# A change to a kernel

A Trainium2 kernel in raw Bass. Each change is traced through the code before it is run; then its result is given, and at the end why.

## The inputs

From the reference program:

~~~python
kernel_name = 'mk_perceiver_d2_seqx_r4_f9bd15'
~~~

The reference program's inputs, by name, type and shape:

~~~text
x: float32 [16, 64, 256]
ctx_1024: float32 [16, 256, 256]
L0_xattn_Wv: float32 [256, 256]
L0_xattn_Wk: float32 [256, 256]
L0_xattn_Wq: float32 [256, 256]
L0_xattn_Wo: float32 [256, 256]
L0_xattn_bo: float32 [256]
L0_attn_Wq: float32 [256, 256]
L0_attn_Wk: float32 [256, 256]
L0_attn_Wv: float32 [256, 256]
L0_attn_Wgamma: float32 [256, 16]
L0_attn_Wf1: float32 [256, 16]
L0_attn_Wf2: float32 [16, 256]
L0_attn_Wog1: float32 [256, 16]
L0_attn_Wog2: float32 [16, 256]
L0_attn_norm_w: float32 [256]
L0_attn_Wo: float32 [256, 256]
L0_ffn_wq: float32 [256, 256]
L0_ffn_bq: float32 [256]
L0_ffn_wk: float32 [256, 256]
L0_ffn_bk: float32 [256]
L0_ffn_wv: float32 [256, 256]
L0_ffn_bv: float32 [256]
L0_ffn_wo: float32 [256, 256]
L0_ffn_bo: float32 [256]
L0_ffn_ln1_g: float32 [256]
L0_ffn_ln1_b: float32 [256]
L0_ffn_ln2_g: float32 [256]
L0_ffn_ln2_b: float32 [256]
L0_ffn_wr: float32 [256, 8]
L0_ffn_w1: float32 [8, 256, 1024]
L0_ffn_b1: float32 [8, 1024]
L0_ffn_w2: float32 [8, 1024, 256]
L0_ffn_b2: float32 [8, 256]
L1_xattn_w_proj: float32 [256, 256]
L1_xattn_b_proj: float32 [256]
L1_attn_W_DQ: float32 [256, 64]
L1_attn_W_UQ: float32 [64, 256]
L1_attn_W_QR: float32 [64, 128]
L1_attn_W_DKV: float32 [256, 64]
L1_attn_W_UK: float32 [64, 256]
L1_attn_W_UV: float32 [64, 256]
L1_attn_W_KR: float32 [256, 8]
L1_attn_W_O: float32 [256, 256]
L1_ffn_W_base: float32 [256, 256]
L1_ffn_b_base: float32 [256]
L1_ffn_W_enc: float32 [8, 256, 64]
L1_ffn_b_enc: float32 [8, 64]
L1_ffn_W_dec: float32 [8, 64, 256]
L1_ffn_b_dec: float32 [8, 256]
L1_ffn_W_down: float32 [8, 256, 64]
L1_ffn_b_down: float32 [8, 64]
L1_ffn_W_up: float32 [8, 64, 256]
L1_ffn_b_up: float32 [8, 256]
L1_ffn_connected_idx: int32 [8]
~~~

## The kernel

This version passes the check below. Parts that the changes do not touch are left out, as marked.

~~~python
from contextlib import ExitStack
import concourse.bass as bass
from concourse import mybir
ALU = mybir.AluOpType
ACT = mybir.ActivationFunctionType
F32 = mybir.dt.float32
BF16 = mybir.dt.bfloat16
I32 = mybir.dt.int32
U32 = mybir.dt.uint32
AX = mybir.AxisListType
P = 128
B = 16
T = 64
S = 256
D = 256
H = 16
HD = D // H
KD = D // P
TOK = B * T
NT = TOK // P
HH = H // KD
VA = HD + 1
EPS = 1e-5
ONE = 1
FP32_EPS = 2.0 ** -23
DROPOUT = 0.2
class Scope:
# ... lines 28 to 30 left out
    def __init__(self, nc, stage):
        self.nc, self.stage, self.stack, self.sems = nc, stage, ExitStack(), []
# ... lines 33 to 38 left out
    def sb(self, name, shape, dtype=F32):
        return self.stack.enter_context(self.nc.sbuf_tensor(f"{self.stage}_{name}", shape, dtype))
    def ps(self, name, shape, dtype=F32):
        return self.stack.enter_context(self.nc.psum_tensor(f"{self.stage}_{name}", shape, dtype))
    def sem(self, name):
        self.sems.append(Scope.pool.pop(0))
        return self.sems[-1]
    def gather_sem(self, name):
        return Scope.whole.enter_context(self.nc.semaphore(f"{self.stage}_{name}"))
    def block(self):
        ended, Scope.ended = Scope.ended, []
# ... lines 50 to 56 left out
        for sem in ended:
# ... lines 58 to 60 left out
POOL = 96
def start_semaphores(nc, stack):
    Scope.pool, Scope.ended = [stack.enter_context(nc.semaphore(f"pooled{i}")) for i in range(POOL)], []
    Scope.whole = stack
    for sem in Scope.pool:
        nc.gpsimd.sem_inc(sem, ONE)
class Steps:
    def __init__(self, eng, sem, start=0):
        self.eng, self.sem, self.start, self.n = eng, sem, start, 0
    def link(self, ins):
        ins.then_inc(self.sem, 1)
# ... lines 72 to 78 stand in the diff
        self.std = sc.sb(f"{name}_std", [P, NT])
        self.rstd = sc.sb(f"{name}_rstd", [P, NT])
        self.ring = NT if keep is not None else 4
# ... lines 82 to 88 stand in the diff
    def variances(self, dve, g):
        for t in (2 * g, 2 * g + 1):
            dve.wait_ge(self.moments_ready, ONE + t + 1)
            self.nc.vector.bn_aggr(self.meanvar[:, t, :], self.parts[:, t, :]).then_inc(self.var_ready, 1)
    def roots(self, act, g):
        act.wait_ge(self.var_ready, ONE + 2 * g + 2)
        self.nc.scalar.activation(self.std[:, 2 * g:2 * g + 2], self.meanvar[:, 2 * g:2 * g + 2, 1], ACT.Sqrt, bias=self.eps[:, 0:1]).then_inc(self.std_ready, 1)
    def inverses(self, dve, g):
        dve.wait_ge(self.std_ready, ONE + g + 1)
        self.nc.vector.reciprocal(self.rstd[:, 2 * g:2 * g + 2], self.std[:, 2 * g:2 * g + 2]).then_inc(self.rstd_ready, 1)
    def scale(self, dve, t):
# ... lines 100 to 103 left out
    def turn(self, pe, t):
# ... lines 105 to 110 left out
    def take(self, act, t):
        act.wait_ge(self.turned, ONE + t + 1)
        cols = slice(t * P, (t + 1) * P)
        if self.gain is None:
            ins = self.nc.scalar.activation(self.xnT[:, :, cols], self.turned_ps[t % 2][:, 0:KD, :], ACT.Copy)
# ... lines 116 to 119 left out
def norm_project_stage(nc, stage, src, eps, ident, xnT, jobs=(), N=512, gain=None, shift=None, keep=None):
    per, chunks, RING = N // P, TOK // N, 4
    with Scope(nc, stage) as sc:
        normed = Normed(nc, sc, "x", src, eps, ident, xnT, gain, shift, keep)
# ... lines 124 to 174 left out
def recurrence_projections_stage(nc, stage, X, eps, ident, xnT, W, rows, r, low_f, low_g, gate):
    N = 512
    RING = 4
    same_head = rows["same_head"]
    with Scope(nc, stage) as sc:
        normed = Normed(nc, sc, "x", X, eps, ident, xnT)
# ... lines 181 to 262 left out
                        mm = nc.tensor.matmul(out[:, :], rows["R_Wf2"][:, m * P:(m + 1) * P], low_f[:, cols(c)], start=True, stop=True)
# ... lines 264 to 267 left out
                            mm = nc.tensor.matmul(out[:, i * D:(i + 1) * D], low_g[:, t * P:(t + 1) * P], rows["R_Wog2"][:, :], start=True, stop=True)
# ... lines 269 to 312 left out
        normed = Normed(nc, sc, "g", gated, eps, ident, sc.sb("outT", [P, KD, TOK]), gain)
        h_ps = [sc.ps(f"h_ps{i}", [T, 4, B // 2, HD]) for i in range(3)]
        y_ps = [sc.ps(f"y_ps{i}", [P, 2, D]) for i in range(2)]
        h_mm, h_taken, y_mm, y_added = (sc.sem(n) for n in ("h_mm", "h_taken", "y_mm", "y_added"))
# ... lines 317 to 384 left out
def attention_inputs_stage(nc, stage, X, Y, eps, ident, xnT, gain, shift, wq, bq, wk, bk, wv, bv, ones, par, QT, keys, vblk):
    N = 512
# ... lines 387 to 389 left out
        y_ps = [sc.ps(f"y_ps{j}", [P, 2, D]) for j in range(2)]
        qk_ps = [sc.ps(f"qk_ps{j}", [P, N]) for j in range(4)]
        zeroed, y_mm, y_taken, k_mm, k_taken, q_mm, q_taken = (sc.sem(n) for n in ("zeroed", "y_mm", "y_taken", "k_mm", "k_taken", "q_mm", "q_taken"))
        with sc.block() as block:
            @block.gpsimd
            def _(pool):
                nc.gpsimd.memset(vblk[:, :, :, :], 0.0).then_inc(zeroed, 1)
# ... lines 397 to 486 left out
        RING = 4
# ... lines 488 to 521 left out
        update = sc.ps("update", [P, KD, B, HD])
        cleared, par_ready, v_ready, o_mm, o_taken = (sc.sem(n) for n in ("cleared", "par_ready", "v_ready", "o_mm", "o_taken"))
# ... lines 524 to 651 left out
            def _(pool):
                nc.gpsimd.memset(tile, value).then_inc(filled, 1)
def context_attention_stage(nc, stage, X, QT, par_q, own, ident, ctxT_d, ctx_d, WkT, WvT, WoT, bo, ones):
    NB = 3
    projected = WkT is not None
    with Scope(nc, stage) as sc:
# ... lines 658 to 660 left out
        vals = [sc.sb(f"vals{j}", [P, 2, 2, 8, 32]) for j in range(2)]
# ... lines 662 to 693 left out
        place = {what: u for u, (what, _) in enumerate(uses)}
        def bank(what):
            return w_ps[place[what] % 3]
        with sc.block() as block:
# ... lines 698 to 854 left out
            def _(dve):
# ... lines 856 to 875 left out
                for n in range(B):
# ... lines 877 to 880 left out
                    for r in range(4):
                        if r == 1 and n % 2 == 0 and n > 0:
                            add(n // 2 - 1)
                        if r not in on_act:
# ... lines 885 to 891 stand in the diff
    with Scope(nc, stage) as sc:
        top = sc.sb("top", [P, 4, 8])
        den = [sc.sb(f"den{j}", [P, 4, 8]) for j in range(2)]
        rden = [sc.sb(f"rden{j}", [P, 4, 8]) for j in range(2)]
        shifted = [sc.sb(f"shifted{r}", [P, 8, T]) for r in range(4)]
# ... lines 897 to 913 left out
        with sc.block() as block:
            @block.tensor
            def _(pe):
# ... lines 917 to 963 left out
                for u in range(NU):
# ... lines 965 to 967 left out
                        transposes(u, n)
                    if u >= 1:
# ... lines 970 to 977 stand in the diff
                        nc.gpsimd.tensor_tensor(of_bank(u, r), of_bank(u, r), rden[u % 2][:, r, :].unsqueeze(2).to_broadcast([P, 8, T]), ALU.mult).then_inc(p_ready, 1)
            @block.scalar
            def _(act):
                def exps(u, r):
# ... lines 982 to 984 left out
                    nc.scalar.activation(of_bank(u, r), shifted[r][:, :, :], ACT.Exp, scale=scale).then_inc(exp_done, 1)
# ... lines 986 to 1050 left out
                add(NU - 1)
E = 8
CAP = 256
# ... lines 1054 to 1061 stand in the diff
        chosen = sc.sb("chosen", [P, NT, 2])
# ... lines 1063 to 1127 stand in the diff
                step.link(nc.vector.tensor_tensor(top2[:, :, :], top2[:, :, :], part[:, :].unsqueeze(2).to_broadcast([P, NT, 2]), ALU.mult))
                step.link(nc.vector.tensor_tensor(top2[:, :, :], top2[:, :, :], fits[:, :, :], ALU.mult))
                step.link(nc.vector.tensor_tensor(part[:, :], top2[:, :, 0], top2[:, :, 1], ALU.add))
# ... lines 1131 to 1264 stand in the diff
        y_mm, y_act, y_dve = sc.sem("y_mm"), sc.sem("y_act"), sc.sem("y_dve")
        def take(copy, i, e, done):
            for b in range(2):
                copy(vblk[e * T:(e + 1) * T, 4 * i + b:4 * i + 4:2, :, e * HD:(e + 1) * HD],
                     y_ps[i][b * T:(b + 1) * T, :, :].rearrange("p t (h e d) -> p t h e d", h=HH, e=2)[:, :, :, e, :]).then_inc(done, 1)
        with sc.block() as block:
            @block.tensor
            def _(pe):
                for t in range(NT):
                    nc.tensor.matmul(y_ps[t // 2][:, t % 2, :], srcT[:, t * P:(t + 1) * P], weights[:, :], start=True, stop=True).then_inc(y_mm, 1)
            @block.scalar
            def _(act):
                for i in range(NT // 2):
                    act.wait_ge(y_mm, ONE + 2 * i + 2)
                    take(lambda out, y: nc.scalar.activation(out, y, ACT.Copy), i, 0, y_act)
            @block.vector
            def _(dve):
                for i in range(NT // 2):
                    dve.wait_ge(y_act, ONE + 2 * i + 2)
                    take(nc.vector.tensor_copy, i, 1, y_dve)
# ... lines 1285 to 1291 left out
        dve_step, pool_step, kr_ready = sc.sem("dve_step"), sc.sem("pool_step"), sc.sem("kr_ready")
# ... lines 1293 to 1305 left out
            def _(pool):
                nc.gpsimd.tensor_tensor(batches(KR_swap[:, :]), batches(KR_swap[:, :]), over_positions(sin), ALU.mult).then_inc(pool_step, 1)
                for g in range(G4):
                    nc.gpsimd.tensor_tensor(batches(Q_swap[:, g, :]), batches(Q_swap[:, g, :]), over_positions(sin), ALU.mult).then_inc(pool_step, 1)
NA = 8
R = 64
N2 = NA // 2
def losses_stage(nc, stage, xnT, encT, w_dec, b_dec, loss):
    N = 512
    work = [(n, m, c) for n2 in range(N2) for m in range(KD) for c in range(TOK // N) for n in (2 * n2, 2 * n2 + 1)]
    RING = 4
# ... lines 1317 to 1356 left out
        chosen = sc.sb("chosen", [P, B])
# ... lines 1358 to 1360 left out
        l_mm, dve_step = sc.sem("l_mm"), sc.sem("dve_step")
# ... lines 1362 to 1367 left out
            def _(pe):
                nc.tensor.matmul(l_ps[:, :, :, :], ones[:, :], loss[:, :, :, :], start=True, stop=True).then_inc(l_mm, 1)
# ... lines 1370 to 1395 left out
def adapted_stage(nc, stage, X, xnT, midT, pick_rows, bias, w_base, w_up, ident, outT, out_d):
    N = 512
# ... lines 1398 to 1403 left out
            def _(pool):
                for j in range(N2):
                    mid = midT[:, j, :].rearrange("p (b t) -> p b t", b=B)
                    nc.gpsimd.tensor_tensor(mid, mid, pick_rows[:, j, :].unsqueeze(2).to_broadcast([P, B, T]), ALU.mult).then_inc(picked, 1)
# ... lines 1408 to 1436 left out
def model(nc, d, out):
    with Scope(nc, "all") as sc:
        X = sc.sb("X", [P, NT, D])
        ident = sc.sb("ident", [P, P])
        par4, par16 = (sc.sb(n, [P, 2]) for n in ("par4", "par16"))
        own = sc.sb("own", [P, 2, 2 * HD])
        eps = sc.sb("eps", [P, 1])
        ones = sc.sb("ones", [P, P])
        xnT = sc.sb("xnT", [P, KD, TOK])
        QT = sc.sb("QT", [P, KD, TOK])
        C_WoT = sc.sb("C_WoT", [P, KD, D])
        C_bo = sc.sb("C_bo", [1, D])
        expert_ids = sc.sb("expert_ids", [P, E])
# ... lines 1450 to 1462 stand in the diff
            @block.sync
# ... lines 1464 to 1476 stand in the diff
                nc.vector.memset(eps[:, :], EPS).then_inc(cst, 1)
                nc.vector.memset(ones[:, :], 1.0).then_inc(cst, 1)
                nc.vector.memset(all_ones[:, :], 1.0).then_inc(cst, 1)
        def dump(X=X):
            stored = sc.sem("stored")
            with sc.block() as block:
                @block.sync
                def _(sp):
                    sp.dma_start(out.rearrange("(t p) d -> p t d", p=P), X[:, :, :]).then_inc(stored, 16)
                    sp.wait_ge(stored, ONE + 16)
# ... lines 1487 to 1501 left out
            return dump()
        with Scope(nc, "ffn") as fs:
            Y = fs.sb("Y", [P, NT, D])
# ... lines 1505 to 1525 stand in the diff
        norm_project_stage(nc, "n7", X, eps, ident, xnT)
        context_attention_stage(nc, "a2", X, xnT, par4, own, ident, d["ctxT"], d["ctx"], None, None, C_WoT, C_bo, ones)
        if STOP == 4:
            return dump()
        with Scope(nc, "mla") as ms:
            def weight(name, shape):
# ... lines 1532 to 1538 left out
            vals = ms.sb("vals", [P, B, HH, 2 * HD])
# ... lines 1540 to 1550 left out
        with Scope(nc, "ada") as fs:
# ... lines 1552 to 1560 left out
            bias = fs.sb("bias", [P, KD, B])
# ... lines 1562 to 1568 left out
STOP = 6
def kernel(**inputs):
# ... lines 1571 to 1575 left out
    a = {
# ... lines 1577 to 1582 left out
        "A_bo": f["L0_xattn_bo"].reshape(1, D),
        "same_head": (p[:, None] // HD == p // HD).astype(np.float32), "head_of": (p[:, None] // HD == np.arange(HH)).astype(np.float32),
        "diag": (p[:, None] % HD == np.arange(HD)).astype(np.float32),
# ... lines 1586 to 1592 stand in the diff
        "B_bv": f["L0_ffn_bv"].reshape(1, D), "B_bo": f["L0_ffn_bo"].reshape(1, D),
        "R_gain": f["L0_attn_norm_w"].reshape(KD, P).T,
        "C_WoT": f["L1_xattn_w_proj"].T, "C_bo": f["L1_xattn_b_proj"].reshape(1, D),
# ... lines 1596 to 1635 left out
~~~

## The check

Each version is built for the chip and then run in the instruction-level simulator with its race detector on. The run must end, and the outputs must be finite and agree with the reference within bounds. A version can fail by a data race, a semaphore race, a deadlock, NaN or inf, wrong values, a read of memory that it has not written, or a refusal by the build. The simulator fills memory that was never written with NaN and refuses most reads of bytes that still belong to an earlier tile.

## Change 1, to the kernel above

~~~diff
--- before.py
+++ after.py
@@ -72,7 +72,7 @@
         self.n += 1
         self.eng.wait_ge(self.sem, ONE + self.start + self.n)
 class Normed:
-    def __init__(self, nc, sc, name, src, eps, ident=None, xnT=None, gain=None, shift=None, keep=None):
+    def __init__(self, nc, sc, name, src, eps, ident=None, xnT=None, gain=None, shift=None, keep=None, turned_ps=None):
         self.nc, self.src, self.eps, self.ident, self.xnT, self.gain, self.shift = nc, src, eps, ident, xnT, gain, shift
         self.parts = sc.sb(f"{name}_parts", [P, NT, 6])
         self.meanvar = sc.sb(f"{name}_meanvar", [P, NT, 2])
@@ -82,7 +82,7 @@
         self.rows = keep if keep is not None else sc.sb(f"{name}_rows", [P, self.ring, D])
         self.moments_ready, self.var_ready, self.std_ready, self.rstd_ready, self.scaled = (sc.sem(f"{name}_{n}") for n in ("moments_ready", "var_ready", "std_ready", "rstd_ready", "scaled"))
         if xnT is not None:
-            self.turned_ps = [sc.ps(f"{name}_turned{j}", [P, 2 * KD, P]) for j in range(2)]
+            self.turned_ps = turned_ps if turned_ps is not None else [sc.ps(f"{name}_turned{j}", [P, 2 * KD, P]) for j in range(2)]
             self.turned, self.taken = sc.sem(f"{name}_turned"), sc.sem(f"{name}_taken")
     def moments(self, dve, t):
         self.nc.vector.bn_stats(self.parts[:, t, :], self.src[:, t, :]).then_inc(self.moments_ready, 1)
@@ -885,7 +885,7 @@
                             take_transposed(n, r)
                 heads(NT - 1)
                 add(NT - 1)
-def batch_attention_stage(nc, stage, X, QT, KT, vblk, ident, WoT, bo, ones, limit=None, scale=1.0):
+def batch_attention_stage(nc, stage, X, QT, KT, vblk, ident, WoT, bo, ones, limit=None, scale=1.0, clear=None):
     NU = NT // 2
     single = limit is not None
     G = 4 if single else KD
@@ -970,8 +970,18 @@
                         output(u - 1)
                     values(u)
                 output(NU - 1)
+            if clear is not None:
+                zeros, rows_d, cleared = clear
+                zeros_ready = sc.sem("zeros_ready")
+                @block.sync
+                def _(sp):
+                    sp.wait_ge(zeros_ready, ONE + 1)
+                    for e in range(E):
+                        sp.dma_start(rows_d[e * CAP:(e + 1) * CAP, :].rearrange("(c p) d -> p c d", p=P), zeros[:, :].rearrange("p (c d) -> p c d", c=CAP // P)).then_inc(cleared, 16)
             @block.gpsimd
             def _(pool):
+                if clear is not None:
+                    nc.gpsimd.memset(zeros[:, :], 0.0).then_inc(zeros_ready, 1)
                 for u in range(NU):
                     for r in range(4):
                         pool.wait_ge(rden_ready, ONE + 4 * u + r + 1)
@@ -1054,8 +1064,17 @@
 FF = 1024
 KF = FF // P
 ROWS = E * CAP
-def routing_stage(nc, stage, hT, wr, upto, all_ones, expert_ids, slot, slot_kept, weight):
+def moe_stage(nc, stage, X, Y, xn, eps, ident, xnT, gain, shift, wr, upto, all_ones, expert_ids, slot, slot_kept, weight, cleared, buf_d, y_d, w1_d, w2_d, w1, w2, w1_in, w2_in, b1, b2):
+    NH = KF // 2
+    RING = 4
     with Scope(nc, stage) as sc:
+        xt_ps = [sc.ps(f"xt_ps{j}", [P, KD, CAP]) for j in range(2)]
+        h_ps = [sc.ps(f"h_ps{j}", [P, 2, CAP]) for j in range(4)]
+        y_ps = [sc.ps(f"y_ps{j}", [P, 2, D]) for j in range(2)]
+        normed = Normed(nc, sc, "x", Y, eps, ident, xnT, gain, shift, xn, turned_ps=[bank[:, :, :].rearrange("p k (c t) -> p (k c) t", t=P) for bank in y_ps])
+        logit_ps = [bank[:, 0, 0:2 * E].rearrange("p (t e) -> p t e", e=E) for bank in h_ps[0:2]]
+        count_ps = [bank[:, 0, 0:4 * E].rearrange("p (t c e) -> p t c e", c=2, e=E) for bank in h_ps[2:4]]
+        total_ps = xt_ps[0][:, 0, 0:E]
         logits = sc.sb("logits", [P, NT, E])
         best = sc.sb("best", [P, NT, 8])
         best_id = sc.sb("best_id", [P, NT, 8], U32)
@@ -1063,65 +1082,87 @@
         onehot = sc.sb("onehot", [P, NT, 2, E])
         onehot16 = sc.sb("onehot16", [P, NT, 2, E], BF16)
         count = sc.sb("count", [P, NT, 2, E])
-        place = sc.sb("place", [P, NT, 2])
-        fits = sc.sb("fits", [P, NT, 2])
-        shifted = sc.sb("shifted", [P, NT, E])
-        expd = sc.sb("expd", [P, NT, E])
+        place, over, row, top2, fits = (sc.sb(n, [P, NT, 2]) for n in ("place", "over", "row", "top2", "fits"))
+        firsts = sc.sb("firsts", [P, NT])
+        shifted, expd = (sc.sb(n, [P, NT, E]) for n in ("shifted", "expd"))
         part = sc.sb("part", [P, NT])
-        top2 = sc.sb("top2", [P, NT, 2])
-        row = sc.sb("row", [P, NT, 2])
-        logit_ps = sc.ps("logit_ps", [P, NT, E])
-        count_ps = sc.ps("count_ps", [P, NT, 2, E])
-        total_ps = sc.ps("total_ps", [P, E])
-        logits_mm, onehot_ready, count_mm, shift_ready, exp_ready, dve_step = (sc.sem(n) for n in ("logits_mm", "onehot_ready", "count_mm", "shift_ready", "exp_ready", "dve_step"))
+        rows = [sc.sb(f"rows{j}", [P, 2, D]) for j in range(2)]
+        rowsT = [sc.sb(f"rowsT{j}", [P, KD, CAP]) for j in range(2)]
+        hidden = [sc.sb(f"hidden{j}", [P, KF, CAP]) for j in range(2)]
+        y = [sc.sb(f"y{j}", [P, 2, D]) for j in range(2)]
+        got = [sc.sb(f"got{i}", [P, D]) for i in range(RING)]
+        got_in = [sc.gather_sem(f"got_in{i}") for i in range(RING)]
+        scattered = sc.gather_sem("scattered")
+        rows_in = [sc.sem(f"rows_in{j}") for j in range(2)]
+        y_out = [sc.sem(f"y_out{j}") for j in range(2)]
+        (logits_mm, logits_read, onehot_ready, count_mm, count_read, chain, kept_ready, shift_ready, exp_ready, x_summed, b2_ready, used) = (sc.sem(n) for n in (
+            "logits_mm", "logits_read", "onehot_ready", "count_mm", "count_read", "chain", "kept_ready", "shift_ready", "exp_ready", "x_summed", "b2_ready", "used"))
+        xt_mm, xt_ready, h_mm, h_ready, y_mm, y_ready = (sc.sem(n) for n in ("xt_mm", "xt_ready", "h_mm", "h_ready", "y_mm", "y_ready"))
+        def expert_rows(d, e, c0, c1):
+            return d.rearrange("(e c p) d -> p (e c) d", p=P, e=E)[:, 2 * e + c0:2 * e + c1, :]
+        def parts(e):
+            return [slice(0, 2)] if e + 1 < E else [slice(0, 1), slice(1, 2)]
+        def y_bank(e, c):
+            return xt_ps[0][:, 0:1, :] if e + 1 == E and c.start == 1 else y_ps[e % 2][:, c, :]
         with sc.block() as block:
-            @block.tensor
-            def _(pe):
-                for t in range(NT):
-                    for k in range(KD):
-                        mm = nc.tensor.matmul(logit_ps[:, t, :], hT[:, k, t * P:(t + 1) * P], wr[:, k, :], start=(k == 0), stop=(k == KD - 1))
-                mm.then_inc(logits_mm, 1)
-                pe.wait_ge(onehot_ready, ONE + 1)
-                for t in range(NT):
-                    for before in range(t + 1):
-                        nc.tensor.matmul(count_ps[:, t, :, :], upto[:, :] if before == t else all_ones[:, :], onehot16[:, before, :, :], start=(before == 0), stop=(before == t))
-                for t in range(NT):
-                    mm = nc.tensor.matmul(total_ps[:, :], all_ones[:, :], onehot16[:, t, 0, :], start=(t == 0), stop=(t == NT - 1))
-                mm.then_inc(count_mm, 1)
-            @block.scalar
-            def _(act):
-                act.wait_ge(shift_ready, ONE + 1)
-                nc.scalar.activation(expd[:, :, :], shifted[:, :, :], ACT.Exp).then_inc(exp_ready, 1)
-                nc.scalar.activation(top2[:, :, :], top2[:, :, :], ACT.Exp).then_inc(exp_ready, 1)
             @block.vector
             def _(dve):
-                step = Steps(dve, dve_step)
-                dve.wait_ge(logits_mm, ONE + 1)
-                step.link(nc.vector.tensor_copy(logits[:, :, :], logit_ps[:, :, :]))
-                for t in range(NT):
-                    ins = nc.vector.max(best[:, t, :], logits[:, t, :])
-                step.link(ins)
-                for t in range(NT):
-                    ins = nc.vector.max_index(best_id[:, t, :], best[:, t, :], logits[:, t, :])
-                step.link(ins)
-                step.link(nc.vector.tensor_copy(chosen[:, :, :], best_id[:, :, 0:2]))
-                step.link(nc.vector.tensor_tensor(onehot[:, :, :, :], chosen[:, :, :].unsqueeze(3).to_broadcast([P, NT, 2, E]),
-                                                  expert_ids[:, :].unsqueeze(1).unsqueeze(1).to_broadcast([P, NT, 2, E]), ALU.is_equal))
-                nc.vector.tensor_copy(onehot16[:, :, :, :], onehot[:, :, :, :]).then_inc(onehot_ready, 1)
-                step.link(nc.vector.tensor_tensor(top2[:, :, :], best[:, :, 0:2], best[:, :, 0:1].to_broadcast([P, NT, 2]), ALU.subtract))
+                step = Steps(dve, chain)
+                def choices(g):
+                    ts = slice(2 * g, 2 * g + 2)
+                    dve.wait_ge(logits_mm, ONE + 2 * g + 2)
+                    nc.vector.tensor_copy(logits[:, ts, :], logit_ps[g % 2]).then_inc(logits_read, 1)
+                    dve.wait_ge(logits_read, ONE + g + 1)
+                    for t in (2 * g, 2 * g + 1):
+                        ins = nc.vector.max(best[:, t, :], logits[:, t, :])
+                    step.link(ins)
+                    for t in (2 * g, 2 * g + 1):
+                        ins = nc.vector.max_index(best_id[:, t, :], best[:, t, :], logits[:, t, :])
+                    step.link(ins)
+                    step.link(nc.vector.tensor_copy(chosen[:, ts, :], best_id[:, ts, 0:2]))
+                    ids = expert_ids[:, :].unsqueeze(1).unsqueeze(1).to_broadcast([P, 2, 2, E])
+                    step.link(nc.vector.tensor_tensor(onehot[:, ts, :, :], chosen[:, ts, :].unsqueeze(3).to_broadcast([P, 2, 2, E]), ids, ALU.is_equal))
+                    nc.vector.tensor_copy(onehot16[:, ts, :, :], onehot[:, ts, :, :]).then_inc(onehot_ready, 1)
+                def rows_of(ts, c):
+                    step.link(nc.vector.scalar_tensor_tensor(row[:, ts, c], chosen[:, ts, c], float(CAP), place[:, ts, c], ALU.mult, ALU.add))
+                    step.link(nc.vector.tensor_scalar(over[:, ts, c], place[:, ts, c], CAP + 0.5, 2.0 * ROWS, ALU.is_gt, ALU.mult))
+                    nc.vector.scalar_tensor_tensor(slot_kept[:, ts, c], row[:, ts, c], -1.0, over[:, ts, c], ALU.add, ALU.add).then_inc(kept_ready, 1)
+                def first_places(g):
+                    ts = slice(2 * g, 2 * g + 2)
+                    dve.wait_ge(count_mm, ONE + g + 1)
+                    nc.vector.tensor_tensor(count[:, ts, :, :], count_ps[g % 2], onehot[:, ts, :, :], ALU.mult).then_inc(count_read, 1)
+                    dve.wait_ge(count_read, ONE + g + 1)
+                    step.link(nc.vector.tensor_reduce(place[:, ts, :], count[:, ts, :, :], AX.X, ALU.add))
+                    rows_of(ts, 0)
+                for g in range(NT // 2 + 1):
+                    if g < NT // 2:
+                        normed.moments(dve, 2 * g)
+                        normed.moments(dve, 2 * g + 1)
+                    if g >= 1:
+                        normed.inverses(dve, g - 1)
+                    if g < NT // 2:
+                        normed.variances(dve, g)
+                    if g >= 1:
+                        normed.scale(dve, 2 * g - 2)
+                        normed.scale(dve, 2 * g - 1)
+                    if g >= 2:
+                        choices(g - 2)
+                    if g >= 3:
+                        first_places(g - 3)
+                choices(3)
+                first_places(2)
+                first_places(3)
+                every = slice(0, NT)
+                dve.wait_ge(count_mm, ONE + NT // 2 + 1)
+                step.link(nc.vector.tensor_tensor(count[:, :, 1, :], onehot[:, :, 1, :], total_ps.unsqueeze(1).to_broadcast([P, NT, E]), ALU.mult))
+                step.link(nc.vector.tensor_reduce(firsts[:, :], count[:, :, 1, :], AX.X, ALU.add))
+                step.link(nc.vector.tensor_tensor(place[:, :, 1], place[:, :, 1], firsts[:, :], ALU.add))
+                rows_of(every, 1)
+                nc.vector.tensor_tensor(top2[:, :, :], best[:, :, 0:2], best[:, :, 0:1].to_broadcast([P, NT, 2]), ALU.subtract).then_inc(shift_ready, 1)
                 nc.vector.tensor_tensor(shifted[:, :, :], logits[:, :, :], best[:, :, 0:1].to_broadcast([P, NT, E]), ALU.subtract).then_inc(shift_ready, 1)
-                dve.wait_ge(count_mm, ONE + 1)
-                step.link(nc.vector.tensor_copy(count[:, :, :, :], count_ps[:, :, :, :]))
-                step.link(nc.vector.tensor_tensor(count[:, :, 1, :], count[:, :, 1, :], total_ps[:, :].unsqueeze(1).to_broadcast([P, NT, E]), ALU.add))
-                step.link(nc.vector.tensor_tensor(count[:, :, :, :], count[:, :, :, :], onehot[:, :, :, :], ALU.mult))
-                step.link(nc.vector.tensor_reduce(place[:, :, :], count[:, :, :, :], AX.X, ALU.add))
                 step.link(nc.vector.tensor_scalar(fits[:, :, :], place[:, :, :], CAP + 0.5, None, ALU.is_lt))
                 step.link(nc.vector.tensor_scalar(place[:, :, :], place[:, :, :], float(CAP), -1.0, ALU.min, ALU.add))
-                step.link(nc.vector.scalar_tensor_tensor(row[:, :, :], chosen[:, :, :], float(CAP), place[:, :, :], ALU.mult, ALU.add))
-                step.link(nc.vector.tensor_copy(slot[:, :, :], row[:, :, :]))
-                step.link(nc.vector.scalar_tensor_tensor(row[:, :, :], fits[:, :, :], -2.0 * ROWS, row[:, :, :], ALU.mult, ALU.add))
-                step.link(nc.vector.tensor_scalar(row[:, :, :], row[:, :, :], 2.0 * ROWS, None, ALU.add))
-                step.link(nc.vector.tensor_copy(slot_kept[:, :, :], row[:, :, :]))
+                step.link(nc.vector.scalar_tensor_tensor(slot[:, :, :], chosen[:, :, :], float(CAP), place[:, :, :], ALU.mult, ALU.add))
                 dve.wait_ge(exp_ready, ONE + 2)
                 step.link(nc.vector.tensor_reduce(part[:, :], expd[:, :, :], AX.X, ALU.add))
                 step.link(nc.vector.reciprocal(part[:, :], part[:, :]))
@@ -1131,134 +1172,181 @@
                 step.link(nc.vector.tensor_scalar(part[:, :], part[:, :], FP32_EPS, None, ALU.max))
                 step.link(nc.vector.reciprocal(part[:, :], part[:, :]))
                 step.link(nc.vector.tensor_tensor(weight[:, :, :], top2[:, :, :], part[:, :].unsqueeze(2).to_broadcast([P, NT, 2]), ALU.mult))
-def scatter_stage(nc, stage, xn, slot_kept, zeros, buf_d):
-    with Scope(nc, stage) as sc:
-        cleared, scattered = sc.sem("cleared"), sc.gather_sem("scattered")
-        with sc.block() as block:
-            @block.sync
-            def _(sp):
+                def hide(e):
+                    if e >= 2:
+                        dve.wait_ge(y_mm, ONE + 2 * (e - 1))
+                    for i in range(NH):
+                        dve.wait_ge(h_mm, ONE + NH * e + i + 1)
+                        for f in range(2):
+                            ins = nc.vector.tensor_scalar(hidden[e % 2][:, 2 * i + f, :], h_ps[i][:, f, :], b1[:, e, 2 * i + f:2 * i + f + 1], 0.0, ALU.add, ALU.max)
+                        ins.then_inc(h_ready, 1)
+                def finish_rows(e):
+                    for c in parts(e):
+                        dve.wait_ge(y_mm, ONE + 2 * e + c.stop)
+                        if e == 0:
+                            dve.wait_ge(b2_ready, ONE + 1)
+                        if e >= 2 and c.start == 0:
+                            dve.wait_ge(y_out[e % 2], ONE + 16 * (e // 2))
+                        nc.vector.scalar_tensor_tensor(y[e % 2][:, c, :], y_bank(e, c), 1.0 - DROPOUT, b2[:, e:e + 1, :].to_broadcast([P, c.stop - c.start, D]), ALU.mult, ALU.add).then_inc(y_ready, 1)
+                hide(0)
                 for e in range(E):
-                    sp.dma_start(buf_d[e * CAP:(e + 1) * CAP, :].rearrange("(c p) d -> p c d", p=P), zeros[:, :].rearrange("p (c d) -> p c d", c=CAP // P)).then_inc(cleared, 16)
+                    if e + 1 < E:
+                        hide(e + 1)
+                    finish_rows(e)
+                for n in range(2 * NT):
+                    dve.wait_ge(got_in[n % RING], 16 * (n // RING + 1))
+                    if n == 0:
+                        dve.wait_ge(x_summed, ONE + NT)
+                    else:
+                        dve.wait_ge(used, ONE + n)
+                    nc.vector.scalar_tensor_tensor(X[:, n // 2, :], got[n % RING][:, :], weight[:, n // 2, n % 2:n % 2 + 1], X[:, n // 2, :], ALU.mult, ALU.add).then_inc(used, 1)
             @block.gpsimd
             def _(pool):
-                pool.wait_ge(cleared, ONE + 16 * E)
+                def scatter(t, c):
+                    nc.gpsimd.indirect_dma_start(out=buf_d, out_offset=bass.IndirectOffsetOnAxis(ap=slot_kept[:, t, c:c + 1], axis=0), in_=xn[:, t, :], in_offset=None,
+                                                 bounds_check=ROWS - 1, oob_is_err=False).then_inc(scattered, 16)
+                pool.wait_ge(*cleared)
                 for t in range(NT):
-                    for c in range(2):
-                        nc.gpsimd.indirect_dma_start(out=buf_d, out_offset=bass.IndirectOffsetOnAxis(ap=slot_kept[:, t, c:c + 1], axis=0), in_=xn[:, t, :], in_offset=None,
-                                                     bounds_check=ROWS - 1, oob_is_err=False).then_inc(scattered, 16)
-                pool.wait_ge(scattered, 16 * 2 * NT)
-def experts_stage(nc, stage, w1_d, w2_d, buf_d, y_d, w1, w2, w_in, b1, b2, ones, gain, shift, ident):
-    with Scope(nc, stage) as sc:
-        rows = [sc.sb(f"rows{j}", [P, 2, D]) for j in range(2)]
-        rowsT = [sc.sb(f"rowsT{j}", [P, KD, CAP]) for j in range(2)]
-        hidden = [sc.sb(f"hidden{j}", [P, KF, CAP]) for j in range(2)]
-        y = [sc.sb(f"y{j}", [P, 2, D]) for j in range(2)]
-        xt_ps = [sc.ps(f"xt_ps{j}", [P, KD, CAP]) for j in range(2)]
-        h_ps = [sc.ps(f"h_ps{j}", [P, 2, CAP]) for j in range(4)]
-        y_ps = [sc.ps(f"y_ps{j}", [P, 2, D]) for j in range(2)]
-        rows_in = [sc.sem(f"rows_in{j}") for j in range(2)]
-        y_out = [sc.sem(f"y_out{j}") for j in range(2)]
-        xt_mm, xt_ready, h_mm, h_ready, y_mm, y_ready = (sc.sem(n) for n in ("xt_mm", "xt_ready", "h_mm", "h_ready", "y_mm", "y_ready"))
-        NH = KF // 2
-        with sc.block() as block:
-            @block.sync
-            def _(sp):
-                def load_rows(e2, j):
-                    sp.dma_start(rows[j][:, :, :], buf_d.rearrange("(e c p) d -> p (e c) d", p=P, e=E)[:, bass.ds(e2, 2), :]).then_inc(rows_in[j], 16)
-                load_rows(0, 0)
-                load_rows(2, 1)
-                with sp.Fori(1, E // 2) as two:
-                    for j in range(2):
-                        e = sp.snap(2 * two + j)
-                        e2 = sp.snap(2 * e)
-                        sp.wait_ge(xt_mm, ONE + e - 1)
-                        load_rows(e2, j)
-                        sp.wait_ge(h_mm, ONE + NH * (e - 1))
-                        sp.dma_start(w1[j][:, :, :], w1_d[bass.ds(e, 1), :, :].rearrange("e (k p) f -> p (e k) f", p=P)).then_inc(w_in[j], 16)
-                        sp.wait_ge(y_mm, ONE + e - 1)
-                        sp.dma_start(w2[j][:, :, :], w2_d[bass.ds(e, 1), :, :].rearrange("e (k p) f -> p (e k) f", p=P)).then_inc(w_in[j], 16)
-            @block.tensor
-            def _(pe):
-                with pe.Fori(0, E // 2) as two:
-                    def turn_rows(j):
-                        pe.wait_ge(rows_in[j], ONE + 16 * two + 16)
-                        pe.wait_ge(xt_ready, ONE + 2 * two)
-                        for k in range(KD):
-                            for c in range(2):
-                                mm = nc.tensor.transpose(xt_ps[j][:, k, c * P:(c + 1) * P], rows[j][:, c, k * P:(k + 1) * P], ident[:, :])
-                        mm.then_inc(xt_mm, 1)
-                    def first_layer(j):
-                        pe.wait_ge(w_in[j], 32 * two + 32)
-                        pe.wait_ge(xt_ready, ONE + 2 * two + j + 1)
-                        for i in range(NH):
-                            pe.wait_ge(h_ready, ONE + NH * (2 * two + j))
-                            for f in range(2):
-                                for k in range(KD):
-                                    mm = nc.tensor.matmul(h_ps[i][:, f, :], w1[j][:, k, (2 * i + f) * P:(2 * i + f + 1) * P], rowsT[j][:, k, :], start=(k == 0), stop=(k == KD - 1))
-                            mm.then_inc(h_mm, 1)
-                    def second_layer(j):
-                        pe.wait_ge(h_ready, ONE + NH * (2 * two + j + 1))
-                        pe.wait_ge(y_ready, ONE + 2 * two)
-                        for c in range(2):
-                            for f in range(KF):
-                                nc.tensor.matmul(y_ps[j][:, c, :], hidden[j][:, f, c * P:(c + 1) * P], w2[j][:, f, :], start=(f == 0), stop=False)
-                            mm = nc.tensor.matmul(y_ps[j][:, c, :], ones[0:1, :], b2[0:1, bass.ds(2 * two + j, 1), :], start=False, stop=True)
-                        mm.then_inc(y_mm, 1)
-                    turn_rows(0)
-                    first_layer(0)
-                    turn_rows(1)
-                    second_layer(0)
-                    first_layer(1)
-                    second_layer(1)
-            @block.scalar
-            def _(act):
-                with act.Fori(0, E // 2) as two:
-                    for j in range(2):
-                        act.wait_ge(xt_mm, ONE + 2 * two + j + 1)
-                        act.wait_ge(h_mm, ONE + NH * 2 * two)
-                        for k in range(KD):
-                            ins = nc.scalar.activation(rowsT[j][:, k, :], xt_ps[j][:, k, :], ACT.Identity, scale=gain[:, k:k + 1], bias=shift[:, k:k + 1])
-                        ins.then_inc(xt_ready, 1)
-                    for j in range(2):
-                        act.wait_ge(y_ready, ONE + 2 * two + j + 1)
-                        act.dma_start(y_d.rearrange("(e c p) d -> p (e c) d", p=P, e=E)[:, bass.ds(4 * two + 2 * j, 2), :], y[j][:, :, :]).then_inc(y_out[j], 16)
+                    pool.wait_ge(kept_ready, ONE + t // 2 + 1)
+                    scatter(t, 0)
+                pool.wait_ge(kept_ready, ONE + NT // 2 + 1)
+                for t in range(NT):
+                    scatter(t, 1)
+                nc.gpsimd.tensor_scalar(b2[:, :, :], b2[:, :, :], 1.0 - DROPOUT, None, ALU.mult).then_inc(b2_ready, 1)
+                for t in range(NT):
+                    nc.gpsimd.tensor_tensor(X[:, t, :], X[:, t, :], Y[:, t, :], ALU.add).then_inc(x_summed, 1)
                 for j in range(2):
-                    act.wait_ge(y_out[j], ONE + 16 * (E // 2))
-            @block.vector
-            def _(dve):
-                with dve.Fori(0, E // 2) as two:
-                    for j in range(2):
-                        dve.wait_ge(y_mm, ONE + 2 * two)
-                        for i in range(NH):
-                            dve.wait_ge(h_mm, ONE + NH * (2 * two + j) + i + 1)
-                            for f in range(2):
-                                ins = nc.vector.tensor_scalar(hidden[j][:, 2 * i + f, :], h_ps[i][:, f, :], b1[:, bass.ds(2 * two + j, 1), 2 * i + f], 0.0, ALU.add, ALU.max)
-                            ins.then_inc(h_ready, 1)
-                        dve.wait_ge(y_mm, ONE + 2 * two + j + 1)
-                        dve.wait_ge(y_out[j], ONE + 16 * two)
-                        nc.vector.tensor_scalar(y[j][:, :, :], y_ps[j][:, :, :], 1.0 - DROPOUT, None, ALU.mult).then_inc(y_ready, 1)
-def combine_stage(nc, stage, X, Y, y_d, slot, weight):
-    RING = 4
-    with Scope(nc, stage) as sc:
-        got = [sc.sb(f"got{i}", [P, D]) for i in range(RING)]
-        got_in = [sc.gather_sem(f"got_in{i}") for i in range(RING)]
-        used, dve_step = sc.sem("used"), sc.sem("dve_step")
-        with sc.block() as block:
-            @block.gpsimd
-            def _(pool):
+                    pool.wait_ge(y_out[j], ONE + 16 * (E // 2 + j))
                 for n in range(2 * NT):
                     if n >= RING:
                         pool.wait_ge(used, ONE + n - RING + 1)
                     nc.gpsimd.indirect_dma_start(out=got[n % RING][:, :], out_offset=None, in_=y_d,
                                                  in_offset=bass.IndirectOffsetOnAxis(ap=slot[:, n // 2, n % 2:n % 2 + 1], axis=0)).then_inc(got_in[n % RING], 16)
-            @block.vector
-            def _(dve):
-                step = Steps(dve, dve_step)
-                step.link(nc.vector.tensor_tensor(X[:, :, :], X[:, :, :], Y[:, :, :], ALU.add))
-                for n in range(2 * NT):
-                    dve.wait_ge(got_in[n % RING], 16 * (n // RING + 1))
-                    dve.wait_ge(used, ONE + n)
-                    nc.vector.scalar_tensor_tensor(X[:, n // 2, :], got[n % RING][:, :], weight[:, n // 2, n % 2:n % 2 + 1], X[:, n // 2, :], ALU.mult, ALU.add).then_inc(used, 1)
+            @block.tensor
+            def _(pe):
+                def logits(t):
+                    pe.wait_ge(normed.taken, ONE + t + 1)
+                    if t % 2 == 0 and t >= 4:
+                        pe.wait_ge(logits_read, ONE + t // 2 - 1)
+                    for k in range(KD):
+                        mm = nc.tensor.matmul(logit_ps[t // 2 % 2][:, t % 2, :], xnT[:, k, t * P:(t + 1) * P], wr[:, k, :], start=(k == 0), stop=(k == KD - 1))
+                    mm.then_inc(logits_mm, 1)
+                def counts(g):
+                    pe.wait_ge(onehot_ready, ONE + g + 1)
+                    if g >= 2:
+                        pe.wait_ge(count_read, ONE + g - 1)
+                    for t in (2 * g, 2 * g + 1):
+                        for other in range(t + 1):
+                            mm = nc.tensor.matmul(count_ps[g % 2][:, t % 2, :, :], upto[:, :] if other == t else all_ones[:, :], onehot16[:, other, :, :], start=(other == 0), stop=(other == t))
+                    mm.then_inc(count_mm, 1)
+                def totals():
+                    for t in range(NT):
+                        mm = nc.tensor.matmul(total_ps, all_ones[:, :], onehot16[:, t, 0, :], start=(t == 0), stop=(t == NT - 1))
+                    mm.then_inc(count_mm, 1)
+                def turn_rows(e):
+                    j = e % 2
+                    pe.wait_ge(rows_in[j], ONE + 16 * (e // 2 + 1))
+                    if e >= 2:
+                        pe.wait_ge(xt_ready, ONE + e - 1)
+                    for k in range(KD):
+                        for c in range(2):
+                            mm = nc.tensor.transpose(xt_ps[j][:, k, c * P:(c + 1) * P], rows[j][:, c, k * P:(k + 1) * P], ident[:, :])
+                    mm.then_inc(xt_mm, 1)
+                def first_layer(e):
+                    j = e % 2
+                    pe.wait_ge(w1_in[j], 16 * (e // 2 + 1))
+                    pe.wait_ge(xt_ready, ONE + e + 1)
+                    for i in range(NH):
+                        if e >= 1:
+                            pe.wait_ge(h_ready, ONE + NH * (e - 1) + i + 1)
+                        for f in range(2):
+                            for k in range(KD):
+                                mm = nc.tensor.matmul(h_ps[i][:, f, :], w1[j][:, k, (2 * i + f) * P:(2 * i + f + 1) * P], rowsT[j][:, k, :], start=(k == 0), stop=(k == KD - 1))
+                        mm.then_inc(h_mm, 1)
+                def second_layer(e, c):
+                    j = e % 2
+                    if c == 0:
+                        pe.wait_ge(w2_in[j], 16 * (e // 2 + 1))
+                        pe.wait_ge(h_ready, ONE + NH * (e + 1))
+                        if e >= 2:
+                            pe.wait_ge(y_ready, ONE + e - 1)
+                    for f in range(KF):
+                        mm = nc.tensor.matmul(y_bank(e, slice(c, c + 1))[:, 0, :], hidden[j][:, f, c * P:(c + 1) * P], w2[j][:, f, :], start=(f == 0), stop=(f == KF - 1))
+                    mm.then_inc(y_mm, 1)
+                normed.turn(pe, 0)
+                normed.turn(pe, 1)
+                for t in range(NT):
+                    logits(t)
+                    if t + 2 < NT:
+                        normed.turn(pe, t + 2)
+                    if t >= 3 and t % 2 == 1:
+                        counts(t // 2 - 1)
+                counts(3)
+                totals()
+                turn_rows(0)
+                turn_rows(1)
+                first_layer(0)
+                for e in range(E):
+                    if e + 1 < E:
+                        first_layer(e + 1)
+                    second_layer(e, 0)
+                    if e + 2 < E:
+                        turn_rows(e + 2)
+                    second_layer(e, 1)
+            @block.scalar
+            def _(act):
+                def take_rows(e):
+                    j = e % 2
+                    act.wait_ge(xt_mm, ONE + e + 1)
+                    if e >= 2:
+                        act.wait_ge(h_mm, ONE + NH * (e - 1))
+                    for k in range(KD):
+                        ins = nc.scalar.activation(rowsT[j][:, k, :], xt_ps[j][:, k, :], ACT.Identity, scale=gain[:, k:k + 1], bias=shift[:, k:k + 1])
+                    ins.then_inc(xt_ready, 1)
+                def store_rows(e):
+                    for c in parts(e):
+                        act.wait_ge(y_ready, ONE + e + c.start + 1)
+                        act.dma_start(expert_rows(y_d, e, c.start, c.stop), y[e % 2][:, c, :]).then_inc(y_out[e % 2], 16)
+                for g in range(NT // 2):
+                    normed.roots(act, g)
+                    if g >= 1:
+                        normed.take(act, 2 * g - 2)
+                        normed.take(act, 2 * g - 1)
+                normed.take(act, NT - 2)
+                normed.take(act, NT - 1)
+                act.wait_ge(shift_ready, ONE + 2)
+                nc.scalar.activation(expd[:, :, :], shifted[:, :, :], ACT.Exp).then_inc(exp_ready, 1)
+                nc.scalar.activation(top2[:, :, :], top2[:, :, :], ACT.Exp).then_inc(exp_ready, 1)
+                take_rows(0)
+                take_rows(1)
+                for e in range(E):
+                    if e + 2 < E:
+                        take_rows(e + 2)
+                    store_rows(e)
+            @block.sync
+            def _(sp):
+                def load_rows(e):
+                    if e >= 2:
+                        sp.wait_ge(xt_mm, ONE + e - 1)
+                    sp.dma_start(rows[e % 2][:, :, :], expert_rows(buf_d, e, 0, 2)).then_inc(rows_in[e % 2], 16)
+                def load_first(e):
+                    sp.wait_ge(h_mm, ONE + NH * (e - 1))
+                    sp.dma_start(w1[e % 2][:, :, :], w1_d[e].rearrange("(k p) f -> p k f", p=P)).then_inc(w1_in[e % 2], 16)
+                def load_second(e):
+                    sp.wait_ge(y_mm, ONE + 2 * (e - 1))
+                    sp.dma_start(w2[e % 2][:, :, :], w2_d[e].rearrange("(k p) f -> p k f", p=P)).then_inc(w2_in[e % 2], 16)
+                sp.wait_ge(scattered, 16 * 2 * NT)
+                load_rows(0)
+                load_rows(1)
+                load_rows(2)
+                load_first(2)
+                load_rows(3)
+                load_first(3)
+                for e in range(2, E):
+                    load_second(e)
+                    if e + 2 < E:
+                        load_rows(e + 2)
+                        load_first(e + 2)
 def value_blocks_stage(nc, stage, srcT, weights, vblk):
     with Scope(nc, stage) as sc:
         y_ps = [sc.ps(f"y_ps{i}", [P, 2, D]) for i in range(NT // 2)]
@@ -1450,13 +1538,14 @@
         l0 = sc.stack.enter_context(Scope(nc, "l0"))
         names = ["A_WkT", "A_WvT", "A_WqT", "A_WoT", "R_Wq", "R_Wk", "R_Wv", "R_Wg", "R_Wo", "R_Wf1", "R_Wog1", "B_Wq", "B_Wk", "B_Wv", "B_Wo", "B_wr"]
         W = {n: l0.sb(n, [P, KD, d[n].shape[1]]) for n in names}
-        rows = {n: l0.sb(n, list(d[n].shape)) for n in ["A_bo", "R_Wf2", "R_Wog2", "R_gain", "same_head", "head_of", "diag", "B_g1", "B_s1", "B_g2", "B_s2", "B_bq", "B_bk", "B_bv", "B_bo", "B_b2"]}
+        rows = {n: l0.sb(n, list(d[n].shape)) for n in ["A_bo", "R_Wf2", "R_Wog2", "R_gain", "same_head", "head_of", "diag", "B_g1", "B_s1", "B_g2", "B_s2", "B_bq", "B_bk", "B_bv", "B_bo"]}
         upto = l0.sb("upto", [P, P], BF16)
         all_ones = l0.sb("all_ones", [P, P], BF16)
         b1 = l0.sb("b1", [P, E, KF])
+        b2 = l0.sb("b2", [P, E, D])
         w1 = [l0.sb(f"w1_{j}", [P, KD, FF]) for j in range(2)]
         w2 = [l0.sb(f"w2_{j}", [P, KF, D]) for j in range(2)]
-        w_in = [sc.stack.enter_context(nc.semaphore(f"w_in{j}")) for j in range(2)]
+        w1_in, w2_in = ([sc.stack.enter_context(nc.semaphore(f"{n}_in{j}")) for j in range(2)] for n in ("w1", "w2"))
         loaded, cst = (sc.stack.enter_context(nc.semaphore(n)) for n in ("loaded", "cst"))
         start_semaphores(nc, sc.stack)
         with sc.block() as block:
@@ -1464,13 +1553,14 @@
             def _(sp):
                 n = 0
                 for dst, src in [(X[:, :, :], d["x"].rearrange("(t p) d -> p t d", p=P)), (ident[:, :], d["ident"]), (par4[:, :], d["par4"]), (par16[:, :], d["par16"]), (own[:, :, :], d["own"]), (C_bo[:, :], d["C_bo"]), (C_WoT[:, :, :], d["C_WoT"].rearrange("(k p) n -> p k n", p=P)), (upto[:, :], d["upto"]), (expert_ids[:, :], d["expert_ids"]),
-                                 (b1[:, :, :], d["B_b1"].rearrange("p (e f) -> p e f", e=E))] \
+                                 (b1[:, :, :], d["B_b1"].rearrange("p (e f) -> p e f", e=E)),
+                                 (b2[:, :, :], d["B_b2"].partition_broadcast(P))] \
                         + [(W[k][:, :, :], d[k].rearrange("(k p) n -> p k n", p=P)) for k in names] + [(rows[k][:, :], d[k]) for k in rows]:
                     sp.dma_start(dst, src).then_inc(loaded, 16)
                     n += 16
                 for j in range(2):
-                    sp.dma_start(w1[j][:, :, :], d["B_w1"][j].rearrange("(k p) f -> p k f", p=P)).then_inc(w_in[j], 16)
-                    sp.dma_start(w2[j][:, :, :], d["B_w2"][j].rearrange("(k p) f -> p k f", p=P)).then_inc(w_in[j], 16)
+                    sp.dma_start(w1[j][:, :, :], d["B_w1"][j].rearrange("(k p) f -> p k f", p=P)).then_inc(w1_in[j], 16)
+                    sp.dma_start(w2[j][:, :, :], d["B_w2"][j].rearrange("(k p) f -> p k f", p=P)).then_inc(w2_in[j], 16)
                 sp.wait_ge(loaded, n)
             @block.vector
             def _(dve):
@@ -1505,21 +1595,18 @@
             keys = fs.sb("keys", [P, KD, B, 2, T])
             vals = fs.sb("vals", [P, B, HH, 2 * HD])
             attention_inputs_stage(nc, "p5", X, Y, eps, ident, xnT, rows["B_g1"], rows["B_s1"], W["B_Wq"], rows["B_bq"], W["B_Wk"], rows["B_bk"], W["B_Wv"], rows["B_bv"], ones, par4, QT, keys, vals)
-            batch_attention_stage(nc, "a1", Y, QT, keys, vals, ident, W["B_Wo"], rows["B_bo"], ones)
-            if STOP == 2.5:
-                return dump(Y)
             xn = fs.sb("xn", [P, NT, D])
             slot, slot_kept = (fs.sb(n, [P, NT, 2], U32) for n in ("slot", "slot_kept"))
             weight = fs.sb("weight", [P, NT, 2])
             buf_d = nc.dram_tensor("expert_rows", (ROWS, D), F32, kind="Internal").ap()
             y_d = nc.dram_tensor("expert_out", (ROWS, D), F32, kind="Internal").ap()
             zeros = fs.sb("zeros", [P, 2 * D])
-            fill_stage(nc, "f6", zeros[:, :], 0.0)
-            norm_project_stage(nc, "n6", Y, eps, ident, xnT, gain=rows["B_g2"], shift=rows["B_s2"], keep=xn)
-            routing_stage(nc, "m1", xnT, W["B_wr"], upto, all_ones, expert_ids, slot, slot_kept, weight)
-            scatter_stage(nc, "m2", xn, slot_kept, zeros, buf_d)
-            experts_stage(nc, "m3", d["B_w1"], d["B_w2"], buf_d, y_d, w1, w2, w_in, b1, rows["B_b2"], ones, rows["B_g2"], rows["B_s2"], ident)
-            combine_stage(nc, "m4", X, Y, y_d, slot, weight)
+            cleared = fs.gather_sem("cleared")
+            batch_attention_stage(nc, "a1", Y, QT, keys, vals, ident, W["B_Wo"], rows["B_bo"], ones, clear=(zeros, buf_d, cleared))
+            if STOP == 2.5:
+                return dump(Y)
+            moe_stage(nc, "m1", X, Y, xn, eps, ident, xnT, rows["B_g2"], rows["B_s2"], W["B_wr"], upto, all_ones, expert_ids, slot, slot_kept, weight, (cleared, 16 * E),
+                      buf_d, y_d, d["B_w1"], d["B_w2"], w1, w2, w1_in, w2_in, b1, b2)
         if STOP == 3:
             return dump()
         l0.stack.close()
@@ -1586,7 +1673,7 @@
         "R_Wq": f["L0_attn_Wq"], "R_Wk": f["L0_attn_Wk"], "R_Wv": f["L0_attn_Wv"], "R_Wg": np.repeat(f["L0_attn_Wgamma"], HD, axis=1), "R_Wo": f["L0_attn_Wo"],
         "R_Wf1": f["L0_attn_Wf1"], "R_Wog1": f["L0_attn_Wog1"], "R_Wf2": f["L0_attn_Wf2"], "R_Wog2": f["L0_attn_Wog2"],
         "upto": np.triu(np.ones((P, P))).astype("bfloat16"), "expert_ids": np.tile(np.arange(E, dtype=np.float32), (P, 1)),
-        "B_wr": f["L0_ffn_wr"], "B_w1": f["L0_ffn_w1"], "B_w2": f["L0_ffn_w2"], "B_b2": f["L0_ffn_b2"].reshape(1, E, D),
+        "B_wr": f["L0_ffn_wr"], "B_w1": f["L0_ffn_w1"], "B_w2": f["L0_ffn_w2"], "B_b2": f["L0_ffn_b2"],
         "B_b1": f["L0_ffn_b1"].reshape(E, KF, P).transpose(2, 0, 1).reshape(P, E * KF),
         "B_Wq": f["L0_ffn_wq"], "B_Wk": f["L0_ffn_wk"], "B_Wv": f["L0_ffn_wv"], "B_Wo": f["L0_ffn_wo"],
         **{"B_" + n: f["L0_ffn_" + o].reshape(KD, P).T for n, o in (("g1", "ln1_g"), ("s1", "ln1_b"), ("g2", "ln2_g"), ("s2", "ln2_b"), ("bq", "bq"), ("bk", "bk"))},
~~~

### Trace

1. The hunks, in order.
   - `Normed` gains `turned_ps`.
   - `batch_attention_stage` gains `clear`: a `zeros_ready` semaphore, a Pool memset of `zeros`, and eight sync DMAs into `expert_rows` that increment `cleared`.
   - Routing, scatter, experts and combine become `moe_stage`, with 8 PSUM banks, aliases over them, about 29 pooled semaphores, and gathered ones.
   - DVE now computes routing per pair of tiles, and slots directly in U32.
   - Pool scatters first choices early, scales `b2`, adds Y to X, then gathers.
   - PE, ACT and SP unroll the expert loop.
   - `b2` becomes `[P, E, D]` and is broadcast on load; `w_in` splits into `w1_in` and `w2_in`.
   - The host passes `B_b2` as is.

2. PSUM. `xt_ps` 2, `h_ps` 4 and `y_ps` 2, each 2·256·4 = 2048 bytes, make 8 banks. `turned_ps` views `y_ps` as `[P,4,128]`, the old shape. Logits sit in h0/h1, counts in h2/h3, totals in xt0. Nothing further is allocated by `Normed`.

3. Could the front end deadlock?
   - DVE g=1 scales tiles 0 and 1. ACT has run roots 0 and 1, then takes 0 and 1.
   - DVE g=2 scales 2 and 3 before `choices(0)`, which needs `logits_mm` 2 past ONE. PE reaches `logits(1)` after `turn(2)`, which needs tile 2 scaled.
   - DVE g=3: `inverses(2)` needs `roots(2)`, after takes 0 and 1. Tiles 4 and 5 are scaled, then `first_places(0)` needs `counts(0)`, which PE runs after `logits(3)` and `turn(5)`. Available.
   - At the end, `choices(3)` needs 8 logits, and `counts(2)` and `counts(3)` need onehot 3 and 4 and count_read 1 and 2. DVE supplies these in order. No cycle in the printed lines.

4. Bank reuse at the front. `logits(4)` rewrites h0 after `logits_read` ≥ ONE+1, the read of g=0. `counts(2)` waits for `count_read` ≥ ONE+1. `totals` writes xt0 while DVE may read h3, a different bank. Count groups within a bank open and close one after another, so `start` does not break a partial sum.

5. Hand-over to the experts. `turn_rows(0)` rewrites xt0 with no `xt_ready` wait. Does DVE still read `total_ps`? That read is linked, then `rows_of(every, 1)` raises `kept_ready` to 5; Pool scatters, SP waits for 256 on `scattered`, and only then does `rows_in` rise. `first_layer(0)` rewrites h0 with no `h_ready` wait, yet needs `xt_ready`, which ACT raises after `shift_ready` ≥ ONE+2, behind every routing read. The same chain puts `second_layer(0, 0)` after all `normed.take` reads of `y_ps`. Closed.

6. Slot arithmetic. `place` is one-based. `row` = 256·chosen+place, `over` = 4096 where place > 256.5, and `slot_kept` = row−1+over. A kept row is 0..2047; a dropped one is at least 4096 and exceeds `ROWS - 1`. Second choices add `firsts`, the total of first choices of that expert, as before. `slot` uses min(place,256)−1. All values are small exact integers, and the fp32-to-U32 conversion was already made by a copy.

7. Early scatters. Do they read `xn` before it is complete? `kept_ready` g follows `count_mm`, which follows logits, `taken` and `turned`; the bodies of `scale` and `turn` are left out. Later DVE writes to `slot_kept[:, :, 1]` interleave with in-flight reads of column 0 but share no bytes. Scatter after clear: `pool.wait_ge(*cleared)` asks for 128, the sum of all eight DMAs. As the Trainium skill's DMA page says, only the full count means landed; every shared DMA semaphore here waits for a total.

8. Expert loop on PE and DVE.
   - e=0: `first_layer(1)` block i needs `h_ready` i+1, from `hide(0)`. `second_layer(0,·)` needs 4.
   - e=2: `hide(2)` waits for `y_mm` 2, the last read of `hidden[0]`. `second_layer(2,0)` waits for `y_ready` 1, so `y_ps[0]` is free.
   - e=7: part 0 uses `y_ps[1]`, part 1 uses xt0. Is xt0 still being read by ACT for expert 6? `first_layer(6)` waited for `xt_ready` 7, so no. DVE reads `y_ps[1]` at `y_mm` 15 while PE writes xt0: separate banks. That is the reason for the detour. For other experts DVE waits for 2e+2, both halves.

9. SP order. It runs rows 2, first 2, rows 3, first 3, then second e, rows e+2, first e+2. `load_second(2)` needs `y_mm` 2 and `load_first(3)` before it needs `h_mm` 8; PE has done both before `second_layer(2,0)`. `load_rows(4)` needs `xt_mm` 3, given by `turn_rows(2)` in trip 0. `load_first(5)` needs 16, from `first_layer(3)` in trip 2, ahead of trip 4. Every later trip keeps that distance.

10. Stores. `finish_rows(e)` waits for `y_out` 16·(e//2): e=2 asks 16, e=7 asks 48, with exactly stores 1, 3, 5 possible by then. Final counts are 64 and 80, matching `16 * (E // 2 + j)`. `store_rows(7)` waits for `y_ready` 8 and 9. ACT takes rows e+2 before storing e; `turn_rows(4)` waits for `rows_in[0]` and `xt_ready` 3, after `second_layer(2,0)` has waited for `y_ready` 1, so no loop closes.

11. Combine. Pool reads `slot` after `y_out`, which descends from DVE work after the linked `slot` write. DVE waits for `x_summed` 8 once and then `used` ≥ ONE+n, which orders each in-place X update. `got` reuse waits for `used` n−3. Pool scales `b2` by 0.8 and `b2_ready` precedes the first `finish_rows`; 0.8·psum+0.8·b2 equals the old result. Pool touches no PSUM, and each DVE operation has at most one PSUM tensor.

12. `zeros_ready` is taken inside an open block. Could its ONE be missing? `pop(0)` takes the oldest entry; the recycling lines are left out, and nothing printed shows an unprepared entry there. The SP wait is ONE+1 with one Pool increment.

13. Space. `b2` costs 8 KiB as the `[1, E, D]` tile already did. In `moe_stage`, rows 4, rowsT 4, hidden 16, y 4, got 4 and small tiles near 3 total 35 KiB. Live data is near 151 KiB, so about 186 of 208. `xn` and `zeros` add 10 KiB during the attention stage, whose full tile list is left out; that sum cannot be formed.

14. No fault follows from the printed lines. The riskiest access is expert 7's second half in xt0, closed by `pe.wait_ge(xt_ready, ONE + e + 1)` in `first_layer(6)`. The residual doubts are attention-stage space and the in-block semaphore. The forecast is that the check should pass.

Verdict before the run: it passes the check (chance of passing: 80 in 100).

### Result

The version passed the check. It also gave the right result on a Trainium2 chip.

## Why change 1 passed

A near version failed with a data race:

~~~text
PsumBankConflict: PSUM bank conflict (core 0): DVE READ(m1_y_ps0) and the earlier PE WRITE(m1_y_ps0) both use PSUM bank 6, partitions 0-31, and nothing orders them: the earlier instruction is PE instruction #2776 and engine DVE is only synchronized with PE instructions through #2764.
Prior Instruction I-8579 :  PE Matmult out=[dt.float32@m1_y_ps0_set+256:[[512, 128], [1, 256]]] in=[dt.float32@l0_w2_0_set+1792:[[2048, 128], [1, 256]], dt.float32@m1_hidden0_set+1920:[[2048, 128], [1, 128]]] start_tensor_calc=False stop_tensor_calc=True tile_size=(128, 128) tile_position=(0, 0)  update:S[pooled41]++1
[cut]
~~~

From that version to this one (the hunks that bear on the fault; 8 others are left out):

~~~diff
--- before.py
+++ after.py
@@ -1101,4 +1101,8 @@
         def expert_rows(d, e, c0, c1):
             return d.rearrange("(e c p) d -> p (e c) d", p=P, e=E)[:, 2 * e + c0:2 * e + c1, :]
+        def parts(e):
+            return [slice(0, 2)] if e + 1 < E else [slice(0, 1), slice(1, 2)]
+        def y_bank(e, c):
+            return xt_ps[0][:, 0:1, :] if e + 1 == E and c.start == 1 else y_ps[e % 2][:, c, :]
         with sc.block() as block:
             @block.vector
@@ -1178,11 +1182,11 @@
                         ins.then_inc(h_ready, 1)
                 def finish_rows(e):
-                    for c in range(2):
-                        dve.wait_ge(y_mm, ONE + 2 * e + c + 1)
-                        if c == 0 and e == 0:
+                    for c in parts(e):
+                        dve.wait_ge(y_mm, ONE + 2 * e + c.stop)
+                        if e == 0:
                             dve.wait_ge(b2_ready, ONE + 1)
-                        if c == 0 and e >= 2:
-                            dve.wait_ge(y_out[e % 2], ONE + 32 * (e // 2))
-                        nc.vector.scalar_tensor_tensor(y[e % 2][:, c, :], y_ps[e % 2][:, c, :], 1.0 - DROPOUT, b2[:, e, :], ALU.mult, ALU.add).then_inc(y_ready, 1)
+                        if e >= 2 and c.start == 0:
+                            dve.wait_ge(y_out[e % 2], ONE + 16 * (e // 2))
+                        nc.vector.scalar_tensor_tensor(y[e % 2][:, c, :], y_bank(e, c), 1.0 - DROPOUT, b2[:, e:e + 1, :].to_broadcast([P, c.stop - c.start, D]), ALU.mult, ALU.add).then_inc(y_ready, 1)
                 hide(0)
                 for e in range(E):
@@ -1263,10 +1267,10 @@
                     j = e % 2
                     if c == 0:
-                        pe.wait_ge(w_in[j], 32 * (e // 2) + 32)
+                        pe.wait_ge(w2_in[j], 16 * (e // 2 + 1))
                         pe.wait_ge(h_ready, ONE + NH * (e + 1))
                         if e >= 2:
-                            pe.wait_ge(y_ready, ONE + 2 * (e - 1))
+                            pe.wait_ge(y_ready, ONE + e - 1)
                     for f in range(KF):
-                        mm = nc.tensor.matmul(y_ps[j][:, c, :], hidden[j][:, f, c * P:(c + 1) * P], w2[j][:, f, :], start=(f == 0), stop=(f == KF - 1))
+                        mm = nc.tensor.matmul(y_bank(e, slice(c, c + 1))[:, 0, :], hidden[j][:, f, c * P:(c + 1) * P], w2[j][:, f, :], start=(f == 0), stop=(f == KF - 1))
                     mm.then_inc(y_mm, 1)
                 normed.turn(pe, 0)
~~~

The easiest place to break is the hand-over of one `y_ps` bank between PE and DVE. `y_ps[j]` is `[P, 2, D]` fp32, 2048 bytes, so both halves share one bank. In the near version `finish_rows` waited for `ONE + 2 * e + c + 1` and read half 0 while PE could still write half 1.

The message fits. The PE write is at `m1_y_ps0_set+256`, which is half 1, with hidden offset 1920 = 7·256+128, its last f. DVE is synchronized only through #2764, and 2776−2764 = 12 equals four transposes of `turn_rows(e + 2)` plus eight matmuls. So #2764 is likely the last matmul of half 0, for an even expert with `e + 2 < E`: 0, 2 or 4.

Now `parts(e)` gives `slice(0, 2)` for experts 0 to 6, and `dve.wait_ge(y_mm, ONE + 2 * e + c.stop)` waits for both halves. Expert 7 stays split, but `y_bank` puts its half 1 in `xt_ps[0]`, free since `xt_ready` 7.

The rule comes from the message and from the Trainium skill's PSUM page: two engines must not be unordered on one bank and quadrant, even at different columns. That page reports a hardware error and wrong data on trn2. The near version on a chip: not run.

The trace in hindsight. The forecast was right. Step 8 decided it: it found both-half waits for experts 0 to 6 and the detour of expert 7 to `xt_ps[0]`, DVE reading at `y_mm` 15.

Recounted: `y_out` totals 64 and 80, `y_ready` 8 and 9, scattered 256, `h_mm` 16 for `load_first(5)`, tiles of 32 KiB plus about 3.

Step 7 rested partly on the left-out bodies of `scale` and `turn`, step 12 on the left-out recycling of semaphores, and step 13 on an incomplete tile list for attention. The pass settles the space and the in-block `zeros_ready` for this build.

To carry over. When a PSUM tile's halves get separate semaphore steps so that a reader can start early, check whether both halves lie in one bank. If so, and in one quadrant, the early read and the later write need an order: for example, the reader waits for the last write to that bank, or the writer waits for the reader before it writes the later half; or the later half goes to a bank whose earlier reader is already waited for.
